# Retuned vector-filler budget, deferred pair sums, a smaller PSUM preparation step and a reordered final down-projection tail

A Trainium2 kernel in Tile, reviewed for correctness before it was run.

## The reference

~~~python
import numpy as np
import jax
import jax.numpy as jnp
def _softmax(x, axis=-1):
    return jax.nn.softmax(x, axis=axis)
def _gelu(x):
    return jax.nn.gelu(x, approximate=True)
def _silu(x):
    return jax.nn.silu(x)
def _sigmoid(x):
    return jax.nn.sigmoid(x)
def _layernorm(x, axis=-1, eps=1e-05):
    m = jnp.mean(x, axis=axis, keepdims=True)
    v = jnp.var(x, axis=axis, keepdims=True)
    return (x - m) / jnp.sqrt(v + eps)
def _scatter_add(tgt, idx, src, axis=0):
    return tgt.at[idx].add(src)
def _segment_sum(src, seg, n):
    return jax.ops.segment_sum(src, seg, n)
kernel_name = 'mk_cond_seq_d1_seqx_r2_8b4419'
def setup_inputs(seed: int=0):
    np.random.seed(seed)
    _w = jnp.asarray
    def _rec_inputs():
        import jax
        import jax.numpy as jnp
        _rk = jax.random.key(seed)
        x = -0.0003929 + 0.9999 * jax.random.normal(jax.random.fold_in(_rk, 1), (4, 1024, 512), jnp.float32)
        _lenS = 1024 - jax.random.randint(jax.random.fold_in(_rk, 7), (4,), 0, max(1, 1024 // 4) + 1, jnp.int32)
        _lenS2 = 1024 - jax.random.randint(jax.random.fold_in(_rk, 8), (4,), 0, max(1, 1024 // 4) + 1, jnp.int32)
        cond_256 = -0.0209273 + 1.04763 * jax.random.normal(jax.random.fold_in(_rk, 11), (4, 128), jnp.float32)
        return (x, cond_256)
    x, cond_256 = _rec_inputs()
    def _L0_cond_setup():
        import jax, jax.numpy as jnp
        import numpy as np
        EPS = 1e-06
        def act_quant(x):
            scale = 127.0 / jnp.clip(jnp.max(jnp.abs(x), axis=-1, keepdims=True), 1e-05, None)
            return jnp.clip(jnp.round(x * scale), -128.0, 127.0) / scale
        def weight_quant(w):
            scale = 1.0 / jnp.clip(jnp.mean(jnp.abs(w)), 1e-05, None)
            return jnp.clip(jnp.round(w * scale), -1.0, 1.0) / scale
        key = jax.random.key(seed)
        k0, k1, k2, k3, k4 = jax.random.split(key, 5)
        B, S, D, FF, C = (4, 2048, 512, 2048, 128)
        return {'x': jax.random.normal(k0, (B, S, D), jnp.float32), 'cond': jax.random.normal(k1, (B, C), jnp.float32), 'norm_w': jax.random.normal(k2, (D, C), jnp.float32) * 0.02, 'up_w': jax.random.normal(k3, (2 * FF, D), jnp.float32) * 0.02, 'down_w': jax.random.normal(k4, (D, FF), jnp.float32) * 0.02}
    _L0_cond_all = _L0_cond_setup()
    _L0_cond_in = {k: v for k, v in _L0_cond_all.items() if k in ('norm_w', 'up_w', 'down_w')}
    del _L0_cond_all
    return {'x': x, 'cond_256': cond_256, 'L0_cond_norm_w': _L0_cond_in['norm_w'], 'L0_cond_up_w': _L0_cond_in['up_w'], 'L0_cond_down_w': _L0_cond_in['down_w']}
def reference(x, cond_256, L0_cond_norm_w, L0_cond_up_w, L0_cond_down_w):
    import jax
    import jax.numpy as jnp
    def _L0_cond_ref(x, cond, norm_w, up_w, down_w):
        import jax, jax.numpy as jnp
        import numpy as np
        EPS = 1e-06
        def act_quant(x):
            scale = 127.0 / jnp.clip(jnp.max(jnp.abs(x), axis=-1, keepdims=True), 1e-05, None)
            return jnp.clip(jnp.round(x * scale), -128.0, 127.0) / scale
        def weight_quant(w):
            scale = 1.0 / jnp.clip(jnp.mean(jnp.abs(w)), 1e-05, None)
            return jnp.clip(jnp.round(w * scale), -1.0, 1.0) / scale
        scale = cond @ norm_w.T + 1.0
        ms = jnp.mean(x * x, axis=-1, keepdims=True)
        h = x * (scale[:, None, :] * jax.lax.rsqrt(ms + EPS))
        u = h @ up_w.T
        val, gate = jnp.split(u, 2, axis=-1)
        h = val * jax.nn.gelu(gate, approximate=False)
        hq = h + jax.lax.stop_gradient(act_quant(h) - h)
        wq = down_w + jax.lax.stop_gradient(weight_quant(down_w) - down_w)
        y = hq @ wq.T
        return y + x
    x = _L0_cond_ref(x, cond_256, L0_cond_norm_w, L0_cond_up_w, L0_cond_down_w)
    return x
_drawn_inputs = setup_inputs
def setup_inputs(seed=0):
    import zlib
    import numpy as np
    out = dict(_drawn_inputs(seed))
    spreads = {}
    factors = {}
    for name, (base, spread) in spreads.items():
        noise = np.random.default_rng([zlib.crc32(name.encode()), seed]).standard_normal(out[name].shape)
        drawn = base * np.exp(spread * noise) if base else spread * noise
        out[name] = jnp.asarray(drawn.astype(out[name].dtype))
    for name, factor in factors.items():
        out[name] = (out[name] * factor).astype(out[name].dtype)
    return out
~~~

## The kernel before

This version passed the check below.

Parts that the change does not touch are left out, as marked.

~~~python
from contextlib import ExitStack
import concourse.bass as bass
import concourse.tile as tile
from concourse import bass_isa, mybir
from concourse.masks import make_identity
from concourse._compat import with_exitstack
F32 = mybir.dt.float32
F16 = mybir.dt.float16
BF16 = mybir.dt.bfloat16
F8 = mybir.dt.float8e4
I32 = mybir.dt.int32
AF = mybir.ActivationFunctionType
ALU = mybir.AluOpType
AX = mybir.AxisListType
PSUM = bass.MemoryType.PSUM
P = 128
EXPONENT = 0x7F800000
MAGIC = 1.5 * 2.0**23
EPS = 1e-6
W_UP = 2.0**12
X_UP = 2.0**8
C_ALL = 7
SX = {0: 0, 1: 1, 4: 2, 5: 3, 6: 4}
SY = {3: 0, 2: 1}
W_AT = {
# ... lines 26 to 38 left out
):
    nc = tc.nc
    PE, ACT, DVE, POOL, SP = nc.tensor, nc.scalar, nc.vector, nc.gpsimd, nc.sync
    B, S, D = x.shape
    C = cond.shape[1]
    FF = down_w.shape[1]
    TOK = 512
    HALF = D // 2
    NA = TOK // P
    NK = D // P
    NJ = FF // P
# ... lines 50 to 52 left out
    cpool = ctx.enter_context(tc.tile_pool(name="const", bufs=1))
    sm = ctx.enter_context(tc.tile_pool(name="small", bufs=2))
    wpool = ctx.enter_context(tc.tile_pool(name="work", bufs=2))
    psum = ctx.enter_context(tc.tile_pool(name="psum", bufs=2, space=PSUM))
    ident = cpool.tile([P, P], F32, name="ident")
    neghalf = cpool.tile([P, 4], F32, name="neghalf")
    DVE.memset(neghalf, -0.5)
    one = cpool.tile([P, 1], F32, name="one")
    DVE.memset(one, 1.0)
    ones = one.to_broadcast([P, P])
    R = cpool.tile([P, 2, NA * 2048], F32, name="R")
    M_AT = NA * C_ALL * HALF
    NSLOT = NJ + 2
    H = cpool.tile([P, NSLOT, 2, TOK], F32, name="H")
    wd = cpool.tile([P, 2, 4, NJ // 2, P], BF16, name="wd")
    wd8 = wd.bitcast(F8).rearrange("p c k j (o y) -> p c k j o y", y=2)
    SXY = cpool.tile([P, 2, 7, 2, HALF], F16, name="SXY")
# ... lines 70 to 82 left out
    rows_dram = tc.dram_tile([B, D], F32, name="rows_dram")
    def t_view(b):
        v = R[:, b % 2].bitcast(F16)[:, : NA * C_ALL * 2 * HALF]
        return v.rearrange("p (a c l k t) -> p a c l k t", a=NA, c=C_ALL, l=2, k=2)
# ... lines 87 to 91 left out
    XP = R[:, 0, 0:4096].bitcast(F16)
    XP = XP.rearrange("p (l k t) -> p l k t", l=2, k=NK)
# ... lines 94 to 96 left out
    A21 = R[:, 0, 6144 : 6144 + 768].bitcast(F16).rearrange("p (n w f) -> p n w f", n=3, w=2)
    def s_tile(g):
        if g >= NJ:
            return SXY[:, (g + 1) % 2]
# ... lines 101 to 107 left out
    def bank(tag, bufs, shape=None, name=None):
        return psum.tile(shape or [P, TOK], F32, name=name or tag, tag=tag, bufs=bufs)
    def po_bank(name, shape=None):
        return bank("po", 3, shape, name)
    scT = cpool.tile([P, NK, B], F32, name="scT")
    dx = cpool.tile([P, B], F32, name="dx")
    ux = cpool.tile([P, B], F32, name="ux")
# ... lines 115 to 139 left out
    def cond_largest(b0, b1):
        v = scT[:, :, b0:b1]
        DVE.tensor_scalar(v, v, 1.0, None, ALU.add)
        mx = sm.tile([P, B], F32, name=f"mx_{b0}", tag="mx")[:, : b1 - b0]
# ... lines 144 to 151 left out
    def cond_range(pm, b0, b1):
        n = b1 - b0
        d4 = sm.tile([B, 1], F32, name=f"d4_{b0}", tag="d4")[:n]
# ... lines 155 to 157 left out
        dg = sm.tile([B, B], F32, name=f"dg_{b0}", tag="dg")[:n, :n]
# ... lines 159 to 173 left out
    def cond_load_scale(b):
        sc = wpool.tile([P, D], F32, name=f"sc_{b}", tag="sc", bufs=1)
# ... lines 176 to 179 left out
    sw = cpool.tile([P, NJ, 2], F32, name="sw")
    sg0 = sm.tile([P, NJ, 2], F32, name="sg_0", tag="sg")
    up_v = up_w.rearrange("(t j p) d -> j p t d", t=2, p=P)
    W_SLOT = {1: 12, 2: 13, 0: 14}
# ... lines 184 to 193 left out
    def w_largest(j, t0=0, t1=2):
        t = slice(t0, t1)
        am = sm.tile([P, 2], F32, name=f"wam_{j}_{t0}", tag="wam")[:, t]
        DVE.tensor_reduce(am, wn(j)[:, t], AX.X, ALU.max, apply_absolute_value=True)
        return am
    def w_factor(j, am, t0=0, t1=2):
# ... lines 200 to 202 left out
        if j not in iv:
            iv[j] = sm.tile([P, 2], F32, name=f"iv_{j}", tag="iv", bufs=3)
# ... lines 205 to 209 left out
    def w_scale(j, ts=(1, 0), eng=POOL):
        for t in ts:
# ... lines 212 to 214 left out
            else:
                eng.tensor_scalar(w, w, r, 1.0, ALU.mult, ALU.mult)
    def w_turn(j, banks=None, ts=(1, 0)):
        if j not in pw:
            pw[j] = banks or [po_bank(f"pw_{j}_{t}") for t in (1, 0)]
        for t in ts:
            n = 1 - t
            for k in range(NK):
                PE.transpose(
                    pw[j][n][:, k * P : (k + 1) * P], wn(j)[:, t, k * P : (k + 1) * P], ident
                )
    def a_parts(j):
        s = s_tile(j)
        return s[:, 0:2], A21[:, j % 3], s[:, 5]
    def w_high(j, ts=(1, 0)):
# ... lines 230 to 253 left out
    def s_parts(j):
        s = s_tile(j)
        return (s[:, 2:5], sf[:, 0:3]), (s[:, 6:7], sf[:, 3:4])
    def s_high(j):
# ... lines 258 to 262 left out
    def s_spill(j):
        SP.dma_start(out=s_dram[j], in_=s_tile(j).rearrange("p c w f -> p (c w f)"))
    CUT = 5 * 2 * HALF
    def s_load_x(g):
        s = s_tile(g)[:, 0:5].rearrange("p c w f -> p (c w f)")
        SP.dma_start(out=s, in_=s_dram[g % NJ, :, :CUT])
    def s_load_y(g):
        s = s_tile(g)[:, 5:7].rearrange("p c w f -> p (c w f)")
        SP.dma_start(out=s, in_=s_dram[g % NJ, :, CUT:])
    wmean = cpool.tile([P, 1], F32, name="wmean")
    wsc = cpool.tile([P, 1], F32, name="wsc")
    wsum = cpool.tile([P, 2 * NK], F32, name="wsum")
    HF = FF // 2
    ND = 2 * NK
# ... lines 277 to 283 left out
    def d_sum(n):
        jk = wpool.tile([P, HF], BF16, name=f"djk_{n}", tag="gm", bufs=1)
        ACT.activation(jk, d_part(n), AF.Abs, accum_out=wsum[:, n : n + 1])
    def d_total():
        part = sm.tile([P, 1], F32, name="wpart", bufs=1)
        DVE.tensor_reduce(part, wsum, AX.X, ALU.add)
        return part
    def d_mean(part):
        pm = po_bank("pmean", [P, 1])
        PE.matmul(pm, ones, part, start=True, stop=True)
        DVE.tensor_scalar(wmean, pm, 1.0 / (D * FF), 1e-5, ALU.mult, ALU.max)
        DVE.reciprocal(wsc, wmean)
    def d_round(n):
        dn = d_part(n)
        DVE.tensor_scalar(dn, dn, wsc, 1.0, ALU.mult, ALU.min)
        DVE.tensor_scalar(dn, dn, -1.0, MAGIC, ALU.max, ALU.add)
    tn = []
    def d_put(n):
        _, u, y = d_at(n)
        if y == 0:
            tn.append(wpool.tile([P, HF], BF16, name=f"tn_{n}", tag="v"))
# ... lines 305 to 311 left out
    D_SUMS = [("T1", "B12", "B11"), ("T2", "B22", "T1"), ("T3", "B22", "B12"), ("T4", "B21", "T2")]
    def d_sums(ns):
        for n, c in [(n, c) for n in ns for c in range(2)]:
            o, m, l = (w_block(name) for name in D_SUMS[n])
# ... lines 316 to 319 left out
    class Tokens:
        def __init__(self, b, a, at=None, nx_at=None):
            self.b, self.a = b, a
            if at is None:
                self.xn = wpool.tile([P, 2, D], F32, name=f"xn_{b}_{a}", tag="xn", bufs=1)
                self.xt = wpool.tile([P, 4, HALF], F32, name=f"xt_{b}_{a}", tag="xt", bufs=1)
            else:
                v = h_slots(at, 2)
                self.xn = v[:, 0]
# ... lines 329 to 332 left out
        def norm(self):
            b, a = self.b, self.a
            jk = self.xt.rearrange("p (h n) d -> p h (n d)", h=2)
            ssq = sm.tile([P, 2], F32, name=f"ssq_{b}_{a}", tag="ssq")
            self.rs = sm.tile([P, 2], F32, name=f"rs_{b}_{a}", tag="rs")
# ... lines 338 to 368 left out
        def high(self):
            if self.nx_at is None:
                self.nx = wpool.tile(
                    [P, C_ALL, 2, HALF], F16, name=f"nx_{self.b}_{self.a}", tag="nx", bufs=1
                )
            else:
                v = h_slots(self.nx_at, 2).bitcast(F16).rearrange("p s h t -> p (s h t)")
                self.nx = v[:, : C_ALL * 2 * HALF].rearrange(
# ... lines 377 to 383 left out
        def turn(self):
            SP.dma_start_transpose(
                t_view(self.b)[:, self.a].rearrange("p c l k t -> p (c l k) t"),
                self.nx.rearrange("p c l d -> p (c l d)"),
            )
    TERMS = [(w, 1 - w, k) for w in (1, 0) for k in range(2)] + [(0, 0, k) for k in range(2)]
    def product(c, g, ps, start, stop):
        s = s_tile(g)[:, SX[c] if c in SX else 5 + SY[c]]
        s = s.rearrange("p w (k f) -> p w k f", k=2)
        tv = t_view(g // NJ)
        o = ps.rearrange("p (a t) -> p a t", t=P)
        for n, (w, l, k) in enumerate(TERMS):
            PE.matmul(
                o, s[:, w, k, :], tv[:, :, c, l, k, :],
                start=start and n == 0, stop=stop and n == len(TERMS) - 1,
                skip_group_check=True,
            )
    def plain(j, t, h, ps):
        gate, a21, a22 = a_parts(j)
        a = [gate[:, 0], gate[:, 1]] if t else [a21, a22]
        a = [v.rearrange("p w (k f) -> p w k f", k=2) for v in a]
        terms = [(w, 1 - w, k) for k in range(NK) for w in (1, 0)]
        high = [(0, 0, k) for k in range(NK)]
        terms = high + terms if j < 2 else terms + high
        for n, (w, l, k) in enumerate(terms):
            PE.matmul(
                ps, a[k // 2][:, w, k % 2, :], XP[:, l, k, h * TOK : (h + 1) * TOK],
                start=n == 0, stop=n == len(terms) - 1,
            )
    sg = {0: sg0}
    def gains(b):
        sg[b] = sm.tile([P, NJ, 2], F32, name=f"sg_{b}", tag="sg")
# ... lines 416 to 422 left out
    def plain_half(j, h, between=nothing):
        pg = bank(*(("A", 2) if h or j == 1 else ("B", 1)), name=f"pg_{j}_{h}")
        plain(j, 1, h, pg)
        t1 = wpool.tile([P, TOK], F32, name=f"g_{j}_{h}", tag="t1")
# ... lines 427 to 431 left out
    def plain_first(between):
# ... lines 433 to 438 left out
        for n, (t, w, l, k) in enumerate(order):
            if n in between:
                between[n]()
            a = [gate[:, 0], gate[:, 1]] if t else [a21, a22]
            a = a[k // 2].rearrange("p w (k f) -> p w k f", k=2)
            PE.matmul(
                ps[t], a[:, w, k % 2, :], XP[:, l, k, :TOK],
                start=w + l + k == 0, stop=l == 1 and k == NK - 1,
            )
        t1 = wpool.tile([P, TOK], F32, name="g_0_0", tag="t1")
# ... lines 449 to 451 left out
    def slot(
        g, x=nothing, y=nothing, z=nothing, early=nothing, mid=(nothing,) * 3, late=nothing
    ):
        up = g < B * NJ
        prev = live.pop(g - 1, None)
        def first_value():
            product(5, g, cur["A"], False, True)
            cur["t2"] = wpool.tile([P, TOK], F32, name=f"t2_{g}", tag="t2")
            ACT.copy(cur["t2"], cur["A"])
        early()
        if up:
            cur = live[g] = {}
            cur["A"] = bank("A", 2, name=f"A_{g}")
            product(0, g, cur["A"], True, True)
            pb = bank("B", 1, name=f"B_{g}")
            ACT.copy(pb, cur["A"])
            cur["E"] = bank("E", 2, name=f"E_{g}")
            product(4, g, cur["E"], True, True)
            cur["v"] = wpool.tile([P, TOK], F32, name=f"v_{g}", tag="v")
            ACT.copy(cur["v"], cur["E"])
            if not prev:
                first_value()
            product(1, g, pb, False, True)
            cur["t1"] = wpool.tile([P, TOK], F32, name=f"t1_{g}", tag="t1")
            ACT.activation(cur["t1"], pb, AF.Gelu, scale=gain(g, 1))
        if prev:
            product(3, g - 1, prev["A"], False, True)
            DVE.scalar_tensor_tensor(
                h_half(g - 1, 0), prev["A"], gain(g - 1, 0), prev["t1"], ALU.mult, ALU.mult
            )
        x()
        if up and prev:
            first_value()
        mid[0]()
        y()
        if prev:
            product(2, g - 1, prev["E"], False, True)
            DVE.tensor_tensor(prev["t2"], prev["E"], prev["t2"], ALU.add)
        mid[1]()
        if prev:
            ACT.activation(prev["t2"], prev["t2"], AF.Gelu, scale=gain(g - 1, 1))
        if up:
            product(6, g, cur["A"], False, True)
            DVE.tensor_tensor(cur["v"], cur["A"], cur["v"], ALU.add)
        mid[2]()
        if prev:
            DVE.scalar_tensor_tensor(
# ... lines 499 to 502 left out
    def pair_max(b, i, h):
        v = h_slots(b * NJ + 2 * i, 2)[:, :, h].rearrange("p j t -> p t j")
        m = m_view(b, h)
        if i == 0:
            return [lambda: DVE.tensor_reduce(m, v, AX.X, ALU.max, apply_absolute_value=True)]
        gm = []
        def largest():
            gm.append(wpool.tile([P, TOK], F32, name=f"gm_{b}_{i}_{h}", tag="gm", bufs=1))
            DVE.tensor_reduce(gm[0], v, AX.X, ALU.max, apply_absolute_value=True)
        return [largest, lambda: DVE.tensor_tensor(m, m, gm[0], ALU.max)]
    ready = sm.tile([P, 1], F32, name="ready", bufs=1)
    DVE.memset(ready, 0.0)
    def get_ready():
        POOL.partition_all_reduce(ready, ready, P, bass_isa.ReduceOp.max)
    def am_tile(b):
        return wpool.tile([P, 2 * TOK], F32, name=f"am_{b}", tag="am", bufs=1)
# ... lines 519 to 521 left out
    def token_scale(h, am):
        c = slice(h * TOK, (h + 1) * TOK)
        yield 0.5, lambda: DVE.tensor_scalar(
            am[:, c], am[:, c], 1e-5, 1.0 / 127.0, ALU.max, ALU.mult
        )
        def part(n):
            c = slice(n * P, (n + 1) * P)
            return lambda: DVE.reciprocal(am[:, c], am[:, c])
        for n in range(h * NA, (h + 1) * NA):
            yield 0.9, part(n)
    def token_turn(b, am, h0=0, h1=2):
        c = slice(h0 * TOK, h1 * TOK)
        SP.dma_start(out=am_dram[b : b + 1, c], in_=am[0:1, c])
    def token_undo(b, dq, h0=0, h1=2):
        n = slice(h0 * NA, h1 * NA)
        v = am_dram[b : b + 1, h0 * TOK : h1 * TOK].rearrange("o (n p) -> p (o n)", p=P)
        SP.dma_start(out=dq[:, n], in_=v)
        def bring():
            DVE.reciprocal(dq[:, n], dq[:, n])
            DVE.tensor_scalar(dq[:, n], dq[:, n], wmean, None, ALU.mult)
        return bring
    def grid_of(b, i, h):
# ... lines 544 to 562 left out
    def down_load(b, h, a):
        xr = wpool.tile([P, D], F32, name=f"xr_{b}_{h}_{a}", tag="xr")
        SP.dma_start(out=xr, in_=xf[rows_of(b, h, a), :])
        return xr
    def down_mm(b, h, a, po, js, y0=0, y1=2):
        q = q_view(b)
        n = NJ // 2
        for j in js:
            PE.matmul(
                po.rearrange("p (y c o) -> p y c o", c=2, o=P),
                q[:, a, h, j],
                wd8[:, :, j // n, j % n, :, y0:y1].rearrange("p c o y -> p y c o"),
                start=j == 0, stop=j == NJ - 1,
            )
    def down_end(b, h, a, po, xr, dq, c=slice(None), eng=SP):
        n = h * NA + a
        DVE.scalar_tensor_tensor(xr, po, dq[:, n : n + 1], xr, ALU.mult, ALU.add)
        eng.dma_start(out=of[rows_of(b, h, a), c], in_=xr)
    class Pair:
# ... lines 582 to 591 left out
        def sums(self, place2=None, place4=None):
            a11, a12, a21 = self.part(0, 0), self.part(0, 1), self.part(1, 0)
            self.s[2] = place2.bitcast(F16) if place2 is not None else self.part(0, 0, F16)
            self.s[4] = place4.bitcast(F16) if place4 is not None else self.part(0, 1, F16)
            DVE.tensor_tensor(a21, a11, a21, ALU.subtract)
            DVE.tensor_tensor(self.s[2], self.s[1], a11, ALU.subtract)
            DVE.tensor_tensor(self.s[4], a12, self.s[2], ALU.subtract)
            self.s[3] = a21
        def product(self, w, name, bank, half, start, stop, both=False):
# ... lines 601 to 603 left out
            for j in range(n):
                m, po = t[:, :, j], bank[:, half * HALF : (half + 1) * HALF]
                po = po.rearrange("p (c o) -> p c o", c=2)
                if both and j == 0:
                    m = m.rearrange("p (y c) o -> p y c o", y=1).to_broadcast([P, 2, 2, P])
                    po = bank.rearrange("p (y c o) -> p y c o", y=2, c=2)
                PE.matmul(
                    po, w[:, j], m, start=start and j == 0, stop=stop and j == n - 1,
                    skip_group_check=True,
                )
        def first(self, banks):
            self.banks = k1, _, k3 = banks
            self.product(self.part(0, 0), "B11", k1, 1, True, True, True)
            ACT.copy(k1[:, :HALF], k1[:, HALF:])
            self.product(self.s[1], "T1", k3, 0, True, True)
            self.product(self.part(0, 1), "B21", k1, 0, False, True)
        def third(self, xrs, dq):
            k1, k2, k3 = self.banks
            self.xrs, self.dq = xrs, dq
            self.product(self.s[2], "T2", k1, 1, False, True)
            ACT.copy(k2[:, HALF:], k1[:, HALF:])
            for h in range(2):
                self.onto(h, k3[:, :HALF], slice(HALF, D))
        def fourth(self):
            k1, k2, _ = self.banks
            self.product(self.s[4], "B22", k1, 1, False, True)
            self.product(self.s[3], "T3", k2, 1, False, True)
            ACT.copy(k2[:, :HALF], k2[:, HALF:])
            self.onto(0, k1, slice(None))
        def fifth(self):
            k2 = self.banks[1]
            self.product(self.part(1, 1), "T4", k2, 0, False, True)
            self.onto(1, k2, slice(None))
            for h in range(2):
                SP.dma_start(out=of[rows_of(self.b, h, self.a), :], in_=self.xrs[h])
        def onto(self, h, v, c):
            n = h * NA + self.a
            xr = self.xrs[h][:, c]
            DVE.scalar_tensor_tensor(xr, v, self.dq[:, n : n + 1], xr, ALU.mult, ALU.add)
    ctx.enter_context(tc.manual_schedule())
    start_t = sm.tile([P, 1], F32, name="start_t", bufs=1)
    eps = sm.tile([P, 1], F32, name="eps", bufs=1)
# ... lines 646 to 655 left out
    ssq0 = sm.tile([P, 8], F32, name="ssq0", bufs=1)
    rs0 = sm.tile([P, 8], F32, name="rs0", bufs=1)
    def first_sum(n, eng=ACT):
        v, j, a = X0[:, n], junk[:, n % 4], ssq0[:, n : n + 1]
        if eng is ACT:
            ACT.activation(j, v, AF.Square, accum_out=a)
        else:
            eng.scalar_tensor_tensor(j, v, 1.0, v, ALU.mult, ALU.mult, accum_out=a)
    def rsqrt_start(t, y):
        z = sm.tile([P, NA], F32, name="newton", bufs=1)
# ... lines 666 to 671 left out
    def first_scale(n, eng):
        r = rs0[:, n : n + 1]
        if eng is ACT:
            ACT.activation(X0[:, n], X0[:, n], AF.Copy, scale=r)
        else:
            eng.tensor_scalar(X0[:, n], X0[:, n], r, 1.0, ALU.mult, ALU.mult)
    def first_turn(n, pts):
        for k in range(NK):
            c = (n % NA) * P
            PE.transpose(pts[k][:, c : c + P], X0[:, n, k * P : (k + 1) * P], ident)
    def first_high(h, k, pt):
        c = slice(h * TOK, (h + 1) * TOK)
# ... lines 684 to 689 left out
    def keep_warm(n):
        pz = bank("A", 2, name="pz")
        for i in range(n):
            PE.matmul(pz, warm[:, :P], warm, start=True, stop=True)
    first_load(0, 2)
    first_load(2, 2)
# ... lines 696 to 717 left out
    cond_undo(pd, 0, 1)
    ptx = [po_bank(f"ptx_0_{k}") for k in range(3)] + [bank("A", 2, name="ptx_0_3")]
    for n in (3, 0, 2, 1):
        first_turn(n, ptx)
# ... lines 722 to 744 left out
    D_LOAD = {0: (4, 5), 1: (6, 7), 2: (0, 1), 3: (2, 3)}
    D_SUM = {1: (4, 5), 2: (6, 7), 3: (0, 1), 4: (2, 3)}
    D_ROUND = {5 + n: n for n in range(ND)}
    TOKENS = {6: 0, 8: 1, 10: 2, 12: 3}
    PAIRS = {
# ... lines 750 to 753 left out
    def first_batch(j, sc):
# ... lines 755 to 763 left out
        t = toks.get(j)
        odd = t is not None and j not in TOKENS
        if j + 1 < NJ:
            s_sums(j + 1)
# ... lines 768 to 796 left out
        for i, h in pairs[2:]:
            for f in pair_max(0, i, h):
                f()
        if t and not odd:
            t.norm()
        if t and not odd:
            t.scale(sc)
        for n in D_SUM.get(j, ()):
# ... lines 805 to 832 left out
    def other_half():
        ptx = [po_bank(f"ptx_1_{k}") for k in range(3)] + [bank("A", 2, name="ptx_1_3")]
        for n in range(NA, 2 * NA):
            first_turn(n, ptx)
# ... lines 837 to 897 left out
    for j in range(3, NJ):
        if j == 5:
            sc = cond_load_scale(1)
        if j == 6:
            cond_bring(1, sc)
        first_batch(j, sc if j >= 5 else None)
    PIECES = [
        (0, 0), (0, 1), (1, 0), (1, 1), (2, 0), (2, 1), (3, 1), (4, 1), (5, 1), (6, 1), (7, 1),
        (3, 0), (4, 0), (5, 0), (6, 0), (7, 0),
    ]
    BY_VECTOR = {(0, 0), (0, 1), (1, 0), (4, 0), (6, 0), (7, 0), (7, 1)}
    DOWN = {10: 0, 11: 1, 12: 2, 13: 3}
    SLOT_US = 9.07
    PAIR_US = 6.2 - 5.1
    D_SUM_AT = {(1, 9): ((0,), (2,)), (1, 10): ((1,), (3,))}
    D_SUM_US = 2.3
    OWN_US = 3.0
    class Filler:
        def __init__(self):
            self.items = []
        def add(self, slot, cost, f, due=None):
            self.items.append((slot, cost, f, due))
        def run(self, now, budget):
            n = 0
            while n < len(self.items):
                slot, cost, f, due = self.items[n]
                assert due is None or now <= due, (now, due)
                if slot > now or (cost > budget and due != now):
                    n += 1
                    if slot <= now:
# ... lines 928 to 933 left out
    AFTER = {"x": "y", "y": "z"}
    def after(now, n=1):
        j, p = now
        for _ in range(n):
            j, p = (j, AFTER[p]) if p in AFTER else (j + 1, "x")
        return j, p
    def add_pair(dve, act, b, i, h, at, then=None):
        steps = pair_max(b, i, h)
        for n, f in enumerate(steps):
            def go(now, f=f, last=n == len(steps) - 1):
                f()
                if last and then:
                    then(now)
            dve.add(at, 1.25 if n == 0 else 0.72, go)
    def add_pieces(dve, act, b, s, pieces, at):
        for i, h in pieces:
            slot = min(2 * i + 2, min(DOWN) - (2 if h else 1))
            def go(now, i=i, h=h, slot=slot):
                quant_scale(b, i, h, s)
                if (i, h) in BY_VECTOR:
                    quant_round(b, i, h)
                else:
                    act.add(after(now), 1.05, lambda now: quant_up(b, i, h), (slot, "y"))
                    act.add(after(now), 1.05, lambda now: quant_down(b, i, h), (slot, "y"))
            cost = 1.29 + (0.8 if (i, h) in BY_VECTOR else 0)
            dve.add(at, cost, go, (slot, "z" if (i, h) in BY_VECTOR else "x"))
    def old_places(a):
        if a == 0:
            v = wpool.tile([P, 2, D], F32, name="sq_0", tag="xn", bufs=1)
            u = wpool.tile([P, 4, HALF], F32, name="sr_0", tag="xt", bufs=1)
            return v[:, 0], v[:, 1], u.rearrange("p n d -> p (n d)")[:, :D]
        if a == 1:
            v = wpool.tile([P, C_ALL, 2, HALF], F16, name="sq_1", tag="nx", bufs=1)
# ... lines 967 to 971 left out
    for b in range(1, B):
# ... lines 973 to 975 left out
        dq = state[b - 1] = sm.tile([P, 2 * NA], F32, name=f"dq_{b}", tag="dq")
        last_pair = NJ // 2 - 1
        for h in range(2):
            add_pair(
                dve, act, b - 1, last_pair, h, (0, "xz"[h]),
                lambda now, h=h: token_max(b - 1, h, am),
            )
        for h in range(2):
            for cost, f in token_scale(h, am):
                dve.add((1, "x"), cost, lambda now, f=f: f())
        add_pieces(dve, act, b - 1, am, PIECES, (2, "x"))
        for i in range(NJ // 2 - 1):
            for h in range(2):
                add_pair(dve, act, b, i, h, (2 * i + 3, "x"))
        steps = {}
        pairs = {}
        if b + 1 < B:
            sc = cond_load_scale(b + 1)
            bring = lambda b=b, sc=sc: cond_bring(b + 1, sc)
            steps[1, "z"] = [(bring, (0.4, 0))]
            p0 = b * NJ + 12
            plan = [
                (None, p0, ((6, "z"), (7, "x"), (7, "y"), (9, "y"), (10, "x"), (10, "z"))),
                (p0 + 4, None, ((9, "y"), (10, "x"), (10, "y"), (11, "y"), (12, "x"), (12, "x"))),
                (None, None, ((10, "y"), (11, "x"), (11, "y"), (13, "x"), (13, "y"), (13, "z"))),
                (p0 + 2, p0 + 4, ((9, "z"), (12, "x"), (12, "y"), (14, "x"), (14, "y"), (14, "z"))),
            ]
            for a, (at, nx_at, places) in enumerate(plan):
                def make(a=a, at=at, nx_at=nx_at, b=b):
                    toks[a] = Tokens(b + 1, a, at, nx_at)
                    toks[a].load()
                fs = [
                    make,
                    lambda a=a: toks[a].norm(),
                    lambda a=a, sc=sc: toks[a].scale(sc),
                    lambda a=a: toks[a].high(),
                    lambda a=a: toks[a].low(DVE),
                    lambda a=a: toks[a].turn(),
                ]
                costs = ((0, 0), (0, 1.6), (0, 1.5), (0, 2.1), (2.6, 0), (0, 0))
                for place, f, c in zip(places, fs, costs):
                    steps.setdefault(place, []).append((f, c))
        for j in range(NJ):
            g = b * NJ + j
            down = b + 1 < B and j in DOWN
            if down:
                pair, a = pairs[j], DOWN[j]
                xrs = [down_load(b - 1, h, a) for h in range(2)]
            early_sums, late_sums = D_SUM_AT.get((b, j), ((), ()))
            left = SLOT_US + PAIR_US * down - OWN_US + 0.4
            left -= D_SUM_US * (len(early_sums) + len(late_sums))
            mine = {p: [sum(c[e] for _, c in steps.get((j, p), ())) for e in range(2)] for p in "xyz"}
            left -= sum(mine[p][0] for p in "xyz")
            act_left = {"x": 2.7, "y": 2.2 if down else 1.1, "z": 0}
            def run(p):
                nonlocal left
                for f, _ in steps.get((j, p), ()):
                    f()
                if p == "x":
                    cap = min(left, 3.9 - mine["x"][0] - (0 if down else mine["y"][0]))
                    left -= cap - dve.run((j, p), cap)
                elif p == "z":
                    left = dve.run((j, p), left)
                if p != "z":
                    act.run((j, p), act_left[p] - mine[p][1])
            def early():
                if down:
                    pair.first([po_bank(f"po_{b}_{a}_{n}") for n in range(3)])
                    pair.sums()
                    next_pair()
                d_sums(early_sums)
            def next_pair():
                if b + 1 < B and j + 1 in DOWN:
                    pairs[j + 1] = Pair(b - 1, DOWN[j + 1])
                    pairs[j + 1].sum1(h_slots(g + 1)[:, 0, 0])
            def more_sums():
                d_sums(late_sums)
                next_pair()
            mid = [nothing] * 3
            if j + 1 == min(DOWN):
                mid[0] = more_sums
            if down:
                mid = [lambda: (pair.third(xrs, dq), d_sums(late_sums)), pair.fourth, lambda: (loads(), pair.fifth())]
            def loads():
                if NJ + 2 <= g + 2 < B * NJ:
                    s_load_x(g + 2)
                if NJ + 2 <= g + 1 < B * NJ:
                    s_load_y(g + 1)
            def late():
                if b == 1 and j + 1 == min(DOWN):
                    for n in range(3):
                        PE.matmul(
                            po_bank(f"po_set_{n}").rearrange("p (a t) -> p a t", t=P),
                            s_tile(g + 1)[:, 0, 0, :P], t_view(b)[:, :, 0, 0, 0, :],
                            start=True, stop=True,
                        )
            if b + 1 == B and j in DOWN and DOWN[j] < 3:
                pairs[DOWN[j]] = Pair(b - 1, DOWN[j])
                places = old_places(DOWN[j])
                pairs[DOWN[j]].sum1(places[0])
                pairs[DOWN[j]].sums(*places[1:])
            if j == 4:
                token_turn(b - 1, am)
            if j == 5:
                bring_dq = token_undo(b - 1, dq)
            if j == 6:
                bring_dq()
            if j == NJ - 1:
                get_ready()
            elif b == 1 and j == 0:
                get_ready()
            slot(g, lambda: run("x"), lambda: run("y"), lambda: run("z"), early, mid, late)
            if not down:
                loads()
        assert not act.items and not dve.items, (b, dve.items, act.items)
    b = B - 1
    am = am_tile(b)
    dq = sm.tile([P, 2 * NA], F32, name="dq_end", tag="dq")
    last = NJ // 2 - 1
    XO = SXY.rearrange("p s c w f -> p (s c w f)").bitcast(F32)
    OLD_AT = {(0, 1): 1792, (1, 1): 2304, (0, 2): 2816, (1, 2): 0, (0, 3): 512}
    old_x = {}
    def old_load(h, a):
        if (h, a) in OLD_AT:
            at = OLD_AT[h, a]
            xr = XO[:, at : at + D]
            SP.dma_start(out=xr, in_=xf[rows_of(b - 1, h, a), :])
        else:
            xr = down_load(b - 1, h, a)
        old_x[h, a] = xr
    old = [pairs[a] for a in range(3)]
    def old_banks(a):
        if a % 2 == 0:
            return [po_bank(f"po_{b}_{a}_{n}") for n in range(3)]
        return [bank(t, 1 if t == "B" else 2, name=f"po_{b}_{a}_{t}") for t in "BAE"]
    def old_first(a):
        old[a].first(old_banks(a))
    def old_third(a):
        old[a].third([old_x[h, a] for h in range(2)], state[b - 1])
    for at in ((0, 0), (1, 0), (0, 1), (1, 1), (0, 2)):
        old_load(*at)
# ... lines 1117 to 1121 left out
    def first_half():
        half_max(0)
        scale = [f for _, f in token_scale(0, am)]
        old_third(0)
        old_first(1)
        old[0].fourth()
        for f in scale[:3]:
            f()
        old_third(1)
        old[0].fifth()
        for f in scale[3:]:
            f()
        token_turn(b, am, 0, 1)
    mid = (nothing, lambda: old_first(2), nothing)
    slot(B * NJ, x=first_half, z=lambda: half_max(1), mid=mid)
    def half_steps(h):
        for i in range(NJ // 2):
            yield lambda i=i: quant_scale(b, i, h, am)
            if i % 3 == 2:
                yield lambda i=i: quant_round(b, i, h)
            else:
                def rounds(i=i):
                    quant_up(b, i, h)
                    quant_down(b, i, h)
                yield rounds
    XR = R[:, (b - 1) % 2, 0 : 2 * NA * D].rearrange("p (n d) -> p n d", d=D)
    def last_loads():
        for n in range(2 * NA):
            SP.dma_start(out=XR[:, n], in_=xf[rows_of(b, n // NA, n % NA), :])
    work = list(half_steps(0))
    for at in ((1, 2), (0, 3)):
        old_load(*at)
    old_load(1, 3)
    old[1].fourth()
    old_third(2)
    for f in work[:1]:
        f()
    old[1].fifth()
    for f in work[1:2]:
        f()
    last_loads()
    pos = [bank("AE"[h], 2, name=f"po_{b}_3_{h}") for h in range(2)]
    down_mm(b - 1, 0, 3, pos[0], range(NJ // 2))
    old[2].fourth()
    for f in work[2:7]:
        f()
    down_mm(b - 1, 0, 3, pos[0], range(NJ // 2, NJ))
    down_mm(b - 1, 1, 3, pos[1], range(NJ))
    old[2].fifth()
    for f in work[7:11]:
        f()
    for h in range(2):
        down_end(b - 1, h, 3, pos[h], old_x[h, 3], state[b - 1])
    for f in work[11:]:
        f()
    work = [f for _, f in token_scale(1, am)] + [lambda: token_turn(b, am, 1, 2)]
    work += list(half_steps(1))
    for h in range(2):
        bring_dq = token_undo(b, dq, h, h + 1)
        if h == 0:
            pos = [po_bank(f"po_end_0_{a}") for a in range(3)] + [bank("E", 2, name="po_end_0_3")]
        else:
            pos = [bank(t, 1 if t == "B" else 2, name=f"po_end_1_{n}") for n, t in enumerate("ABEA")]
        ys = [2] * (NA - 1) + [1 if h else 2]
        cut = NJ - 4
        for j in range(0, cut, 2):
            for a in range(NA):
                down_mm(b, h, a, pos[a][:, : HALF * ys[a]], (j, j + 1), 0, ys[a])
            for f in work[:4]:
                f()
            del work[:4]
        for f in work:
            f()
        work = []
        bring_dq()
        for a in range(NA):
            c, xr = slice(0, HALF * ys[a]), XR[:, h * NA + a]
            down_mm(b, h, a, pos[a][:, c], range(cut, NJ), 0, ys[a])
            down_end(b, h, a, pos[a][:, c], xr[:, c], dq, c)
    c = slice(HALF, D)
    po = po_bank("po_end")[:, c]
    down_mm(b, h, a, po, range(NJ), 1, 2)
    down_end(b, h, a, po, xr[:, c], dq, c, ACT)
_INS = ["x", "cond_256", "L0_cond_norm_w", "L0_cond_up_w", "L0_cond_down_w"]
_OUTS = [((4, 1024, 512), "float32")]
def kernel(**inputs):
    import numpy as _np
    import concourse.bacc as _bacc
    import concourse.tile as _tile
    from concourse import mybir as _mybir
    from concourse.bass_utils import run_bass_kernel_spmd as _run
    nc = _bacc.Bacc("TRN2", target_bir_lowering=False, num_devices=1)
    arrays, args = {}, []
    for name in _INS:
        a = _np.ascontiguousarray(inputs[name])
        arrays[f"in_{name}_dram"] = a
        args.append(nc.dram_tensor(f"in_{name}_dram", a.shape, _mybir.dt.from_np(a.dtype), kind="ExternalInput").ap())
    for i, (shape, dtype) in enumerate(_OUTS):
        dt = _mybir.dt.from_np(_np.dtype(dtype))
        args.append(nc.dram_tensor(f"out_{i}_dram", shape, dt, kind="ExternalOutput").ap())
    with _tile.TileContext(nc) as tc:
        glu_quant_kernel(tc, *args)
    r = _run(nc, [arrays], core_ids=[0])
    got = tuple(r.results[0][f"out_{i}_dram"] for i in range(len(_OUTS)))
    return got[0]
~~~

## The change

The change smooths VectorE's load around the slots that start the Strassen-style down products. It charges the late weight sums and the first pair sum to the x window, and it forms the next pair's sum after `pair.fourth()` instead of at the slot's start. Of the three `po` banks it prepares only the one that later accumulates onto ScalarE-written data without being opened by a matmul. At the tail it moves three quantising steps ahead of `old[2].fifth()` and issues the second token-scale load early.

~~~diff
--- before.py
+++ after.py
@@ -1022,18 +1022,19 @@
                 pair, a = pairs[j], DOWN[j]
                 xrs = [down_load(b - 1, h, a) for h in range(2)]
             early_sums, late_sums = D_SUM_AT.get((b, j), ((), ()))
             left = SLOT_US + PAIR_US * down - OWN_US + 0.4
-            left -= D_SUM_US * (len(early_sums) + len(late_sums))
+            more = D_SUM_US * len(late_sums) + 0.7 * (j + 1 == min(DOWN) and b + 1 < B)
+            left -= D_SUM_US * len(early_sums) + more
             mine = {p: [sum(c[e] for _, c in steps.get((j, p), ())) for e in range(2)] for p in "xyz"}
             left -= sum(mine[p][0] for p in "xyz")
             act_left = {"x": 2.7, "y": 2.2 if down else 1.1, "z": 0}
             def run(p):
                 nonlocal left
                 for f, _ in steps.get((j, p), ()):
                     f()
                 if p == "x":
-                    cap = min(left, 3.9 - mine["x"][0] - (0 if down else mine["y"][0]))
+                    cap = min(left, 3.9 - mine["x"][0] - (0 if down else mine["y"][0] + more))
                     left -= cap - dve.run((j, p), cap)
                 elif p == "z":
                     left = dve.run((j, p), left)
                 if p != "z":
@@ -1041,9 +1042,8 @@
             def early():
                 if down:
                     pair.first([po_bank(f"po_{b}_{a}_{n}") for n in range(3)])
                     pair.sums()
-                    next_pair()
                 d_sums(early_sums)
             def next_pair():
                 if b + 1 < B and j + 1 in DOWN:
                     pairs[j + 1] = Pair(b - 1, DOWN[j + 1])
@@ -1054,22 +1054,22 @@
             mid = [nothing] * 3
             if j + 1 == min(DOWN):
                 mid[0] = more_sums
             if down:
-                mid = [lambda: (pair.third(xrs, dq), d_sums(late_sums)), pair.fourth, lambda: (loads(), pair.fifth())]
+                mid = [lambda: (pair.third(xrs, dq), d_sums(late_sums)), lambda: (pair.fourth(), next_pair()), lambda: (loads(), pair.fifth())]
             def loads():
                 if NJ + 2 <= g + 2 < B * NJ:
                     s_load_x(g + 2)
                 if NJ + 2 <= g + 1 < B * NJ:
                     s_load_y(g + 1)
             def late():
                 if b == 1 and j + 1 == min(DOWN):
-                    for n in range(3):
-                        PE.matmul(
-                            po_bank(f"po_set_{n}").rearrange("p (a t) -> p a t", t=P),
-                            s_tile(g + 1)[:, 0, 0, :P], t_view(b)[:, :, 0, 0, 0, :],
-                            start=True, stop=True,
-                        )
+                    banks = [po_bank(f"po_set_{n}") for n in range(3)]
+                    PE.matmul(
+                        banks[1].rearrange("p (a t) -> p a t", t=P),
+                        s_tile(g + 1)[:, 0, 0, :P], t_view(b)[:, :, 0, 0, 0, :],
+                        start=True, stop=True,
+                    )
             if b + 1 == B and j in DOWN and DOWN[j] < 3:
                 pairs[DOWN[j]] = Pair(b - 1, DOWN[j])
                 places = old_places(DOWN[j])
                 pairs[DOWN[j]].sum1(places[0])
@@ -1166,19 +1166,21 @@
     for f in work[2:7]:
         f()
     down_mm(b - 1, 0, 3, pos[0], range(NJ // 2, NJ))
     down_mm(b - 1, 1, 3, pos[1], range(NJ))
+    for f in work[7:10]:
+        f()
     old[2].fifth()
-    for f in work[7:11]:
+    for f in work[10:11]:
         f()
     for h in range(2):
         down_end(b - 1, h, 3, pos[h], old_x[h, 3], state[b - 1])
     for f in work[11:]:
         f()
     work = [f for _, f in token_scale(1, am)] + [lambda: token_turn(b, am, 1, 2)]
     work += list(half_steps(1))
+    bring_dq = [token_undo(b, dq, 0, 1)]
     for h in range(2):
-        bring_dq = token_undo(b, dq, h, h + 1)
         if h == 0:
             pos = [po_bank(f"po_end_0_{a}") for a in range(3)] + [bank("E", 2, name="po_end_0_3")]
         else:
             pos = [bank(t, 1 if t == "B" else 2, name=f"po_end_1_{n}") for n, t in enumerate("ABEA")]
@@ -1192,9 +1194,11 @@
             del work[:4]
         for f in work:
             f()
         work = []
-        bring_dq()
+        if h == 0:
+            bring_dq.append(token_undo(b, dq, 1, 2))
+        bring_dq[h]()
         for a in range(NA):
             c, xr = slice(0, HALF * ys[a]), XR[:, h * NA + a]
             down_mm(b, h, a, pos[a][:, c], range(cut, NJ), 0, ys[a])
             down_end(b, h, a, pos[a][:, c], xr[:, c], dq, c)
~~~

## The check

The check is the build for the chip, then a run in the instruction-level simulator with its race detector on. The run must end, and the outputs must be finite and agree with the reference within bounds. The ways it can end:

A. it passes
B. a data race: two accesses to the same memory (SBUF, PSUM or DRAM) that nothing orders, a PSUM bank conflict among them
C. a semaphore race: a wait that different increments can meet, or an increment or clear that is not ordered with a wait and can change what the wait sees
D. deadlock or hang: instructions wait on each other for ever, whether the build finds the cycle, the simulator stops, or the run times out
E. NaN or inf turns up in an output or on the way
F. wrong values: finite, but they differ from the reference by more than the check allows
G. a read of memory that was never written or still holds another tile's data, or an access out of bounds
H. the build refuses the kernel: no space, an operand or instruction that the hardware rules do not allow, or a check of the builder such as low-precision accumulation
I. the chip stops the program with an error

## The review, before the run

**PSUM preparation in `late()` (least trusted).** `Pair` uses three `po` banks.
- `k1` opens with `both=True`, `start=True`. The broadcast write covers all 512 columns, so every written-bit is set.
- `k3` opens half 0 with `start=True`, and only `k3[:, :HALF]` is read. Its half-1 bits stay clear.
- `k2` is never opened by a matmul. `ACT.copy(k2[:, HALF:], k1[:, HALF:])` is followed by `product(self.s[3], "T3", k2, 1, False, True)`. The Trainium skill's PSUM page says ScalarE writes leave the bits alone, so k2's bits must already be set.

One prepared bank is therefore enough, provided it is the one k2 gets. `po_set_0` and `po_set_2` are never written, so they take no slot. First writes in a pair come in the order k1, k3, k2.

With oldest-free or round-robin slots, `po_set_1` takes X and leaves Y, Z, X. Then k1=Y, k3=Z, k2=X. Releases follow the last reads: k3 in `third`, k1 in `fourth`, k2 in `fifth`. The next pair gets k1=Z, k3=Y, k2=X, so k2 stays on X through b=1, b=2, `old[0]` and `old[2]`. `old[1]` uses A, B and E, as before. If slots followed tile() order, `banks[1]` would also be k2's place.

Only a lowest-index choice would put k2 on an unprepared bank and drop the copied partial sums. Two allocated but unused tiles are a smaller build risk.

**Filler budget.** Only j=9 of b=1 and b=2 changes.
- For b=1, `more` is 3.0, so `left` is 1.17 and the x cap is 0.9, where both were 1.87.
- For b=2, the cap is 3.2 instead of 3.9.

The danger is a late quant piece. `Tokens` for a=1 loads at (9,"y") into `p0 + 4`, the physical slots of batch b-1's j=14 and 15, and `(7, 0)` is only due at (9,"z"). Tracing PIECES in order from (2,"x"), `(7, 0)` runs in slot 6, or slot 7 if unused x budget is lost. No DVE piece is left at slot 9, and ACT budgets are unchanged.

What slips is `pair_max` for i=3. Slot 9 takes none of it for b=1, and slot 10 has 0.37. Slots 11 to 13 absorb the backlog, and i=6 fits slot 15, so `assert not act.items and not dve.items` holds. Part of `Filler.run` is hidden. Its `if slot <= now:` branch appears to keep order, which `gm[0]` needs.

**`next_pair()` after `fourth`.** It writes `h_slots(g + 1)[:, 0, 0]`. That scratch is read by `first` and `sums` in slot j+1. `h_half(g+1, 0)` is written in slot j+2. At j=11 it lands on slot 12 of the batch, where a=0's `nx` was last read by `turn` at (10,"z"). `sum1` reads `q` of a+1, which `turn` overwrites only after that pair has finished. Safe.

**Tail token scales.** `token_turn(b, am, 1, 2)` sits sixth in `work`, which is drained before `bring_dq.append(token_undo(b, dq, 1, 2))`. The DRAM write therefore precedes the read in program order, on a tracked tile. The load fills `dq[:, 4:8]` while `bring_dq[0]` works on `dq[:, 0:4]`. Each closure keeps its own `n`. Safe.

**Steps 7 to 9 ahead of `old[2].fifth()`.** They quantise batch 3 using H and batch 3's q. `fifth` uses batch 2's q, bank k2 and `xrs`. No wait points back, so there is no cycle. `work[10:11]` and `work[11:]` cover the rest exactly once.

**Other checks.** The matmul in `late()` reads the x part of `s_tile(g + 1)`, already loaded as before. Its output is never read, so it cannot spread NaN. Shapes, dtypes and semaphore generation are unchanged.

Chances: A 76, B 2, C 1, D 3, E 1, F 10, G 2, H 4, I 1.

Forecast: A.

## The result

The version passed the check.

## An earlier try

An earlier version of this change produced NaN or inf:

~~~text
NonfiniteError: am_dram_92 has 512 nan elements, 100%
~~~

From that version to this one:

~~~diff
--- before.py
+++ after.py
@@ -1172,35 +1172,37 @@
     old[2].fifth()
     for f in work[10:11]:
         f()
     for h in range(2):
         down_end(b - 1, h, 3, pos[h], old_x[h, 3], state[b - 1])
     for f in work[11:]:
         f()
     work = [f for _, f in token_scale(1, am)] + [lambda: token_turn(b, am, 1, 2)]
     work += list(half_steps(1))
-    bring_dq = [token_undo(b, dq, h, h + 1) for h in range(2)]
+    bring_dq = [token_undo(b, dq, 0, 1)]
     for h in range(2):
         if h == 0:
             pos = [po_bank(f"po_end_0_{a}") for a in range(3)] + [bank("E", 2, name="po_end_0_3")]
         else:
             pos = [bank(t, 1 if t == "B" else 2, name=f"po_end_1_{n}") for n, t in enumerate("ABEA")]
         ys = [2] * (NA - 1) + [1 if h else 2]
         cut = NJ - 4
         for j in range(0, cut, 2):
             for a in range(NA):
                 down_mm(b, h, a, pos[a][:, : HALF * ys[a]], (j, j + 1), 0, ys[a])
             for f in work[:4]:
                 f()
             del work[:4]
         for f in work:
             f()
         work = []
+        if h == 0:
+            bring_dq.append(token_undo(b, dq, 1, 2))
         bring_dq[h]()
         for a in range(NA):
             c, xr = slice(0, HALF * ys[a]), XR[:, h * NA + a]
             down_mm(b, h, a, pos[a][:, c], range(cut, NJ), 0, ys[a])
             down_end(b, h, a, pos[a][:, c], xr[:, c], dq, c)
     c = slice(HALF, D)
     po = po_bank("po_end")[:, c]
     down_mm(b, h, a, po, range(NJ), 1, 2)
     down_end(b, h, a, po, xr[:, c], dq, c, ACT)
~~~

## Which parts matter

Each of these was run through the same check:

- the change without its part at lines 1035 to 1035 (from `cap = min(left, 3.9 - mine["x"][0] - (0 if down else mine["y"][0]))`) of the kernel before: passed the check
- the change without its part at lines 1066 to 1071 (from `for n in range(3):`) of the kernel before: passed the check

## Why

The place closest to failing is the tail's load of the second half of the token scales. `token_turn(b, am, 1, 2)` writes columns 512 to 1023 of row `b` = 3 of `am_dram`, and `token_undo(b, dq, 1, 2)` reads them back. The write is an entry in `work`. `token_scale(1, am)` yields five steps (one `tensor_scalar` and four reciprocals), so it is the sixth of 5 + 1 + 16 = 22 entries.

With `cut` = 12, the loop over `j` makes six trips and takes up to four entries per trip. The write is therefore issued in the second trip, `j` = 2. `bring_dq.append(token_undo(b, dq, 1, 2))` stands after the drain, so the read follows the write in program order and the tracking makes it wait.

The earlier try differed only here: `bring_dq = [token_undo(b, dq, h, h + 1) for h in range(2)]` issued both loads before the loop. Dependencies come from the order in which the code issues accesses, so the load could not wait for a write issued later. The tool named `am_dram_92` with 512 NaN elements, 100%. That is exactly one half of a row, and the first half had already been written by `token_turn(b, am, 0, 1)` in `first_half`.

The second risk is the bank in `k2`. No matmul with `start=True` opens it. ScalarE copies into it, and `product(self.s[3], "T3", k2, 1, False, True)` adds on top. ScalarE writes do not change the written bits, so the bits must already be set. The change cuts three preparing matmuls to one, through `banks[1]`; tiles 0 and 2 are never written.

Slots are given at first write, and a pair first writes `k1`, `k3`, then `k2`. If the freed slot longest idle is taken first, `k2` gets the prepared slot. It then keeps it, because banks are also last read in the order `k3`, `k1`, `k2`. A `k2` on a bank that last served as `k3` would lose its partial sum, since `k3` opens only half 0 and clears the bits of half 1.

The run with the three-bank loop restored also passed, so both forms pass the check. No run left out all preparation, so whether `k2`'s bits would have been set anyway is not settled. The slot rule itself is inferred.

The filler budget changes only at `j` = 9, and it can move VectorE filler work to a later window or slot. For `b` = 1, `more` is 3.0, `left` is 1.17 and the cap is 0.9 instead of 1.87. For `b` = 2 the cap is 3.2 instead of 3.9. A tighter cap could trip `assert due is None or now <= due` or leave items for the assert at the end of the batch. Both held, and the run without `+ more` in `cap` passed too.

`next_pair()` moves from the start of a slot to after `pair.fourth()`. It still runs in slot `j`, before the next trip reads `pairs[j]`. Its scratch `h_slots(g + 1)[:, 0, 0]` is read in slot `j + 1` and overwritten by `h_half` one slot later. Forming it later moves it only further from the old readers of that space. This part and the moved `work[7:10]` had no run of their own.

## On a chip

The pass does not show that the written bits behind `k2` behave the same on a chip; the Trainium skill's PSUM page says a mistake there gives wrong numbers and no error. Whether the new budgets save any time is also open, since nothing shown measures it.

## The review in hindsight

The forecast was right. The step that decided it for the tail was "The DRAM write therefore precedes the read in program order", reached by finding `token_turn(b, am, 1, 2)` sixth in `work` and seeing that `work` is drained before the append. The earlier try shows that this is the order that matters: with the read issued first, the half row came back all NaN.

The pass is consistent with the PSUM argument, though no run isolates it. It identified `k2` as the only bank that needs its bits set beforehand, and it used first-write order rather than `po_bank` call order. Its rotation of slots rests on an allocation rule that no line confirms. The review named the lowest-index case that could break it, but its "Only" is too narrow, since a choice of the most recently freed slot would also give `k2` a bank other than the prepared one.

The tail load got a short paragraph near the end, and E got 1. That was sound for this version, since the order had been established, but the earlier try shows that moving the load ahead of the drain is a small slip that reads a DRAM half before it is written.

## What to carry to other kernels

When a load through a DRAM scratch buffer is hoisted, find the write of the same columns and check that it is issued earlier in the code, counting through any deferred list of closures. Automatic dependency tracking cannot make a read wait for a write that the code issues later. When the preparation of PSUM banks is trimmed, list for each bank whether a matmul with `start=True` opens the columns later accumulated on, since ScalarE writes do not set the written bits.
